# A change to a kernel

A Trainium2 kernel in raw Bass. Each change is traced through the code before it is run; then its result is given, and at the end why.

## The inputs

From the reference program:

~~~python
kernel_name = 'mk_flamingo_gated_d1_seqx_r4_9675d2'
~~~

The reference program's inputs, by name, type and shape:

~~~text
x: float32 [4, 1024, 256]
ctx_768: float32 [4, 64, 192]
mask_BxS2_bk0: bool [4, 64]
g_xattn: float32 [1]
g_ffn: float32 [1]
L0_xattn_ln_x_g: float32 [192]
L0_xattn_ln_x_b: float32 [192]
L0_xattn_ln_l_g: float32 [256]
L0_xattn_ln_l_b: float32 [256]
L0_xattn_qn_g: float32 [64]
L0_xattn_kn_g: float32 [64]
L0_xattn_Wq: float32 [256, 256]
L0_xattn_Wkv: float32 [512, 192]
L0_xattn_Wlkv: float32 [512, 256]
L0_xattn_Wo: float32 [256, 256]
L0_xattn_bo: float32 [256]
L0_ffn_w_router: float32 [256, 8]
L0_ffn_w1: float32 [8, 256, 1024]
L0_ffn_b1: float32 [8, 1024]
L0_ffn_w2: float32 [8, 1024, 256]
L0_ffn_b2: float32 [8, 256]
~~~

## The kernel

This version passes the check below. Parts that the changes do not touch are left out, as marked.

~~~python
from contextlib import ExitStack
import concourse.bass as bass
from concourse import mybir
F32 = mybir.dt.float32
F32R = mybir.dt.float32r
BF16 = mybir.dt.bfloat16
I32 = mybir.dt.int32
U8 = mybir.dt.uint8
ALU = mybir.AluOpType
ACT = mybir.ActivationFunctionType
AX = mybir.AxisListType.X
P = 128
def flamingo_gated_layer(nc, x, ctx_768, mask, g_xattn, g_ffn, ln_x_g, ln_x_b, ln_l_g, ln_l_b, qn_g, kn_g,
                         Wq, Wkv, Wlkv, Wo, bo, w_router, w1, b1, w2, b2, out):
    B, S, D = x.shape
# ... lines 16 to 18 left out
    NE = w_router.shape[1]
    HID = w1.shape[2]
    T = S // P
    NT = T + 1
    EC = D // P
    PAIRS = H // 2
    PC = 3 * P
    HALF = S // 2
    HT = T // 2
    KT = NT
    WINDOWS = PAIRS * B
    UNITS = 2 * KT
    GROUPS = UNITS // 2
    NG = WINDOWS * GROUPS
    TILES = WINDOWS * NT
    RING = 4
    LEAD = 7
    BLOCK = 32
    EPS, RMS_EPS = 1e-5, 1e-8
    SCALE = float(DH) ** -0.5
    SAFE = 60.0
    TM = 256
    MH = TM // P
    NTOK = B * S
    REGION = NTOK + TM
    ROW = D + 2
# ... lines 45 to 51 stand in the diff
        pad_at = persistent.enter_context(nc.sbuf_tensor("pad_at", [P, NE], I32))
        tile_count = persistent.enter_context(nc.sbuf_tensor("tile_count", [P, 1], I32))
        tile_row = persistent.enter_context(nc.sbuf_tensor("tile_row", [P, NTILES], I32))
        tile_switch = persistent.enter_context(nc.sbuf_tensor("tile_switch", [P, NTILES], I32))
        b1_raw = persistent.enter_context(nc.sbuf_tensor("b1_raw", [P, HC], F32))
        b2_raw = persistent.enter_context(nc.sbuf_tensor("b2_raw", [P, D], F32))
        ident = persistent.enter_context(nc.sbuf_tensor("ident", [P, P], F32))
        lnf = persistent.enter_context(nc.sbuf_tensor("lnf", [P, 2, HALF], F32))
        xr = persistent.enter_context(nc.sbuf_tensor("xr", [P, T, D], F32))
        xn = persistent.enter_context(nc.sbuf_tensor("xn", [P, T, D], F32))
        Q1 = persistent.enter_context(nc.sbuf_tensor("Q1", [P, H, S], F32R))
        K1 = persistent.enter_context(nc.sbuf_tensor("K1", [P, H, S + P], F32R))
        flat = lambda a: a[:].rearrange("p a b -> p (a b)")
        xrow = flat(lnf)[:, 0:MH * ROW].rearrange("p (m r) -> p m r", m=MH)
        x_loaded = persistent.enter_context(nc.semaphore("x_loaded"))
        w1_raw = flat(xr).rearrange("p (c h) -> p c h", c=EC)
        w2_raw = flat(xn).rearrange("p (c d) -> p c d", c=HC)
        w1_hi, w1_lo = (flat(Q1)[:, k * EC * HID:(k + 1) * EC * HID].rearrange("p (c h) -> p c h", c=EC) for k in range(2))
        w2_hi, w2_lo = (flat(K1)[:, k * HC * D:(k + 1) * HC * D].rearrange("p (c d) -> p c d", c=HC) for k in range(2))
        w1_parts = [tuple(w[:, :, k * HID // 2:(k + 1) * HID // 2] for w in (w1_raw, w1_hi, w1_lo)) for k in range(2)]
        w2_parts = [tuple(w[:, k * HC // 2:(k + 1) * HC // 2, :] for w in (w2_raw, w2_hi, w2_lo)) for k in range(2)]
        with ExitStack() as ctx:
            def sb(name, shape, dt=F32):
                return ctx.enter_context(nc.sbuf_tensor(name, shape, dt))
            def sem(name):
                return ctx.enter_context(nc.semaphore(name))
            w_hi = sb("w_hi", [P, EC, PAIRS * PC], F32R)
            w_lo = sb("w_lo", [P, EC, PAIRS * PC], F32R)
            wo = sb("wo", [P, EC, D])
# ... lines 81 to 96 left out
            bo_row = sb("bo_row", [P, D])
            tbo = sb("tbo", [P, D])
            shift = sb("shift", [P, 1])
            minus_half = sb("minus_half", [P, 16])
            iota_i = sb("iota_i", [P, 16], I32)
# ... lines 102 to 112 left out
            xb = sb("xb", [P, 2, T, D])
            ln_hi = sb("ln_hi", [P, EC, S], F32R)
            ln_lo = sb("ln_lo", [P, EC, S], F32R)
# ... lines 116 to 124 left out
            p_ring = sb("p_ring", [P, RING, S])
            o_sb = sb("o_sb", [P, 2, HALF])
            den = sb("den", [P, S])
            den_inv = sb("den_inv", [P, HALF // BLOCK])
            att = sb("att", [P, PAIRS, S])
            yT = sb("yT", [P, EC, S])
# ... lines 131 to 151 left out
            slot_i = sb("slot_i", [P, 2, T], I32)
            tiles_i = sb("tiles_i", [P, NE], I32)
            tiles = sb("tiles", [P, NE])
            ends = sb("ends", [P, NE])
            jump = sb("jump", [P, NE])
            tile_i = sb("tile_i", [P, NTILES], I32)
# ... lines 158 to 207 left out
            den_step = sem("den_step")
            den_ready = sem("den_ready")
            att_ready = sem("att_ready")
            o_done = sem("o_done")
            x2_stored = sem("x2_stored")
            st2_ready = sem("st2_ready")
            mv2_ready = sem("mv2_ready")
            var2_ready = sem("var2_ready")
            rstd2_ready = sem("rstd2_ready")
            y_ready = sem("y_ready")
            y2_ready = sem("y2_ready")
            yT_done = sem("yT_done")
            logits_done = sem("logits_done")
            route = sem("route")
            ez_ready = sem("ez_ready")
            chosen_ready = sem("chosen_ready")
            rank_done = sem("rank_done")
            base_ready = sem("base_ready")
# ... lines 226 to 232 stand in the diff
            first_cut = sem("first_cut")
            pads_known = sem("pads_known")
            rows_known = sem("rows_known")
            pads_filled = sem("pads_filled")
            passed = sem("passed")
            NCONST = 16
            NPOOL = 16
            ROUTE = 19
            CUTS = 6
            block = ctx.enter_context(nc.Block())
            def tile_at(g):
                c = g + LEAD
                return c if NT <= c < TILES else None
            def turned_at(g):
                c = g + LEAD - 1
                return c if NT <= c < TILES else None
            def mid_uses(w, i):
                b = w // 2
# ... lines 251 to 278 left out
                        yield g % 2, name
                for n, name in enumerate(tail_uses):
                    yield n % 2, name
            bank_of, before = {}, {}
            for k, name in bank_uses():
                bank_of[name] = k
                before[name] = sum(bank_of[other] == k for other in before)
            def bank(name):
                return psF[bank_of[name]]
            def wait_bank_free(pe, name):
                if before[name] > 0:
                    pe.wait_ge(bank_read[bank_of[name]], before[name])
            def wait_bank_read(eng, name):
                eng.wait_ge(bank_read[bank_of[name]], before[name] + 1)
            def load_sequence(sp, b):
                sp.dma_start(xr[:], x[b].rearrange("(t p) d -> p t d", p=P)).then_inc(seq_loaded, 16)
                sp.dma_start(cr[:], ctx_768[b]).then_inc(seq_loaded, 16)
                sp.dma_start(mask_u8[:], mask[b:b + 1].rearrange("a s -> s a")).then_inc(seq_loaded, 16)
# ... lines 297 to 303 stand in the diff
            def turned_heads(c):
                f, t = divmod(c, NT)
                n = P if t < T else SC
                ps = bank(("tile", c))
                return ps[:, 0:n], ps[:, P:P + n], f % 2, slice(t * P, t * P + n), t < T
            def norm_group(i):
                if i == 4:
                    return lnf[:, 0, 0:2 * SC].rearrange("p (c n) -> p c n", c=2), lc_hi[:, :, 0:SC], lc_lo[:, :, 0:SC]
                hb, c = divmod(i, EC)
                cols = slice(hb * HALF, (hb + 1) * HALF)
                return lnf[:, i % 2, :], ln_hi[:, c, cols], ln_lo[:, c, cols]
            def weight_groups():
                for c in range(EC):
                    for pair in range(PAIRS):
                        cols = slice(pair * PC, (pair + 1) * PC)
                        yield psS[c][:, pair, 0:PC], w_hi[:, c, cols], w_lo[:, c, cols]
                for c in range(2):
                    yield psO[c][:], wc_hi[:, c, :], wc_lo[:, c, :]
            @block.sync
            def _(sp):
                load_sequence(sp, 0)
                sp.dma_start(wst_q, Wq.rearrange("(b p) e -> p b e", p=P)).then_inc(weights_loaded, 16)
                sp.dma_start(wst_l, Wlkv.rearrange("(b p) e -> p b e", p=P)).then_inc(weights_loaded, 16)
                sp.dma_start(wst_c[:, :, 0:DC], Wkv.rearrange("(b p) e -> p b e", p=P)).then_inc(weights_loaded, 16)
                sp.dma_start(wst_o, Wo.rearrange("(b p) e -> p b e", p=P)).then_inc(weights_loaded, 16)
                sp.wait_ge(pool_const, 2)
                column = lambda v: v.rearrange("(d a) -> d a", a=1)
                wide = lambda v: v.rearrange("(a d) -> a d", a=1)
                for dst, src in (
                    (gl[:], ln_l_g.rearrange("(c p) -> p c", p=P)), (bl[:], ln_l_b.rearrange("(c p) -> p c", p=P)),
                    (gx[:, 0:1], column(ln_x_g[0:P])), (bx[:, 0:1], column(ln_x_b[0:P])),
                    (gx[0:DC - P, 1:2], column(ln_x_g[P:DC])), (bx[0:DC - P, 1:2], column(ln_x_b[P:DC])),
                    (qg[0:DH, :], column(qn_g)), (qg[DH:P, :], column(qn_g)),
                    (kg[0:DH, :], column(kn_g)), (kg[DH:P, :], column(kn_g)),
                    (qg_row[:], wide(qn_g).to_broadcast([P, DH])), (kg_row[:], wide(kn_g).to_broadcast([P, DH])),
                    (gate_raw[:, 0:1], wide(g_xattn).to_broadcast([P, 1])),
                    (gate_raw[:, 1:2], wide(g_ffn).to_broadcast([P, 1])),
                    (bo_row[:], wide(bo).to_broadcast([P, D])),
                    (router[:], w_router.rearrange("(c p) e -> p c e", p=P)),
                ):
# ... lines 344 to 352 stand in the diff
                    sp.wait_ge(mask_ready, b)
                    load_sequence(sp, b)
                    if b >= 2:
                        store_tokens(sp, b - 2)
                sp.wait_ge(xn_ready, B * 3)
                sp.wait_ge(xb_ready, B * 2)
                sp.dma_start(w1_raw, w1[0].rearrange("(c p) h -> p c h", p=P)).then_inc(raw_loaded, 16)
                sp.wait_ge(xT_done, B * 5)
                sp.dma_start(w2_raw, w2[0].rearrange("(c p) d -> p c d", p=P)).then_inc(raw_loaded, 16)
                store_tokens(sp, B - 2)
                store_tokens(sp, B - 1)
                sp.wait_ge(pads_known, 1)
                for e in range(NE):
                    at = sp.value_load(pad_at[0:1, e:e + 1], min_val=0, max_val=NE * REGION - TM)
                    sp.dma_start(routed[bass.ds(at, TM)].rearrange("(m p) r -> p m r", p=P), pad_rows[:]).then_inc(pads_filled, 16)
                sp.wait_ge(pads_filled, 16 * NE)
                sp.wait_ge(rows_known, 1)
                row = sp.value_load(tile_row[0:1, 0:1], min_val=0, max_val=NE * REGION - TM)
# ... lines 371 to 377 stand in the diff
                for a, value in ((gx, 0.0), (bx, 0.0), (ident, 0.0), (tri, 1.0), (ones, 1.0), (minus_half, -0.5), (pad_rows, 0.0),
                                 (var_in, 1.0), (base, 0.0)):
                    pool.memset(a[:], value).then_inc(pool_const, 1)
                pool.wait_ge(pool_const, 4)
                pool.affine_select(out=ident[:], in_=ident[:], compare_op=ALU.not_equal, fill=1.0, base=0,
                                   pattern=[[-1, P]], channel_multiplier=1).then_inc(ident_ready, 1)
                pool.affine_select(out=tri[:], in_=tri[:], compare_op=ALU.is_gt, fill=0.0, base=0,
                                   pattern=[[1, P]], channel_multiplier=-1).then_inc(ident_ready, 1)
                for a, value in ((wst_c[:, :, DC:2 * P], 0.0), (cn[:, DC:2 * P], 0.0), (lc_hi[:, :, SC:P], 0.0), (lc_lo[:, :, SC:P], 0.0),
                                 (K1[:, :, S + SC:S + P], 0.0), (V[:], 1.0)):
                    pool.memset(a if a.dtype == F32 else a.bitcast(F32), value).then_inc(pool_const, 1)
                pool.wait_ge(pool_const, NPOOL - 1)
                pool.memset(V[SC:P, T:2 * KT:KT, :], 0.0).then_inc(pool_const, 1)
                pool.wait_ge(pool_const, NPOOL)
                pool.iota(iota_i[:, 0:8], [[1, 8]], base=0, channel_multiplier=0).then_inc(iota_done, 1)
                pool.iota(iota_i[:, 8:16], [[P, 8]], base=0, channel_multiplier=1).then_inc(iota_done, 1)
                pool.iota(tile_i[:], [[1, NTILES]], base=0, channel_multiplier=0).then_inc(iota_done, 1)
                pool.engine_nop().then_inc(zero_ready, 1)
# ... lines 396 to 407 left out
                def residual(b, half):
                    if half == 0:
                        pool.wait_ge(seq_loaded, b * 48 + 48)
                        if b >= 2:
                            pool.wait_ge(x2_stored, (b - 1) * 16)
                            pool.wait_ge(y_ready, (b - 1) * T)
                    t = slice(half * HT, (half + 1) * HT)
                    pool.tensor_tensor(xb[:, b % 2, t, :], xr[:, t, :], tbo[:].unsqueeze(1).to_broadcast([P, HT, D]),
                                       ALU.add).then_inc(xb_ready, 1)
                def scatter(b, part):
# ... lines 418 to 420 left out
                    for t in range(part * 2, part * 2 + 2):
                        for k in range(2):
                            pool.indirect_dma_start(routed, bass.IndirectOffsetOnAxis(ap=slot_i[:, k, t:t + 1], axis=0),
                                                    rows[k][:, t, :], None,
                                                    bounds_check=NE * REGION - 1).then_inc(scattered, 16)
                def second_rows(b):
                    pool.wait_ge(y_ready, b * T + T)
                    pool.tensor_copy(rows[1][:, :, 0:D], rows[0][:, :, 0:D]).then_inc(y2_ready, 1)
# ... lines 429 to 459 left out
            def _(act):
# ... lines 461 to 561 left out
                act.activation(rows[1][:, :, 0:D], rows[0][:, :, 0:D], ACT.Copy).then_inc(y2_ready, 1)
                act.wait_ge(raw_loaded, 64)
                for raw, hi, _ in w1_parts + w2_parts:
                    act.activation(hi, raw, ACT.Copy).then_inc(first_hi_ready, 1)
            @block.vector
            def _(dve):
# ... lines 568 to 573 left out
                def norm_variance(b):
# ... lines 575 to 579 left out
                    dve.tensor_scalar(var_in[:, 0:T], mv[:, 0:T, 1], 1.0 + EPS, EPS * EPS, ALU.mult, ALU.add)
                    dve.tensor_scalar(var_in[0:SC, T:NT], mv[0:SC, T, 1:2], EPS, None, ALU.add).then_inc(var_ready, 1)
                def norm_rows(b, part):
                    if part == 0:
# ... lines 584 to 586 left out
                        dve.tensor_scalar(cn[:, 0:DC], cr[:], mv[0:SC, T, 0:1], rstd[0:SC, T:NT], ALU.subtract,
                                          ALU.mult).then_inc(xn_ready, 1)
                    for t in range(part * HT, part * HT + HT):
                        ins = dve.tensor_scalar(xn[:, t, :], xr[:, t, :], mv[:, t, 0:1], rstd[:, t:t + 1], ALU.subtract, ALU.mult)
                    ins.then_inc(xn_ready, 1)
                def mask_to_bias(b):
                    m = mask_bias[:, b % 2:b % 2 + 1]
                    dve.tensor_scalar(m, mask_u8[:], 3e38, -3e38, ALU.mult, ALU.add).then_inc(mask_cut, 1)
# ... lines 595 to 600 left out
                def mean_squares(c):
# ... lines 602 to 605 left out
                    dve.tensor_reduce(ss[0:p, c % 2, h], sq[0:p, c % 2, n].rearrange("p (h d) -> p h d", d=DH),
                                      AX, ALU.add).then_inc(ss_ready, 1)
                    dve.wait_ge(ss_ready, c + 1)
                    dve.tensor_scalar(ssm[0:p, c % 2, h], ss[0:p, c % 2, h], 1.0 / DH, RMS_EPS * RMS_EPS, ALU.mult,
                                      ALU.max).then_inc(ssm_ready, 1)
                def scale_heads(c):
# ... lines 612 to 616 left out
                    dve.tensor_tensor(
                        qkd[0:p, c % 2, n].rearrange("p (h d) -> p h d", d=DH),
                        bank(("tile", c))[0:p, n].rearrange("p (h d) -> p h d", d=DH),
                        rr[0:p, c % 2, h].unsqueeze(2).to_broadcast([p, heads, DH]), ALU.mult).then_inc(qkd_ready, 1)
                def heads_lo(c):
                    q_src, k_src, f, cols, with_q = turned_heads(c)
                    dve.wait_ge(qk_hi_ready, c + 1)
                    if with_q:
                        dve.scalar_tensor_tensor(out=q_lo[:, f, cols], in0=q_src, scalar=gqk[:, 0:1],
                                                 in1=q_hi[:, f, cols].bitcast(F32), op0=ALU.mult, op1=ALU.subtract)
# ... lines 627 to 633 left out
                def quotients(k, odd):
# ... lines 635 to 648 left out
                    dve.tensor_tensor(att[v, pair, n * HALF:(n + 1) * HALF], o_sb[v, odd, :], den[v, cols],
                                      ALU.mult).then_inc(att_ready, 1)
                def residual(b, q):
# ... lines 652 to 654 left out
                    for n in range(2):
                        xt = xb[:, b % 2, 2 * q + n, :]
                        ins = dve.scalar_tensor_tensor(out=xt, in0=bank(name)[:, n * D:(n + 1) * D], scalar=gate[:, 0:1], in1=xt,
                                                       op0=ALU.mult, op1=ALU.add)
                    ins.then_inc(bank_read[bank_of[name]], 1)
                def second_stats(b, q):
                    wait_bank_read(dve, ("out", b, q))
                    for t in (2 * q, 2 * q + 1):
                        dve.bn_stats(st2[:, t, :], xb[:, b % 2, t, :]).then_inc(st2_ready, 1)
                def second_variance(b):
# ... lines 665 to 669 left out
                    dve.tensor_scalar(var2[:], mv2[:, :, 1], EPS, None, ALU.add).then_inc(var2_ready, 1)
                def normed_rows(b, part):
                    if part == 0:
                        dve.wait_ge(rstd2_ready, b + 1)
                    for t in range(part * HT, part * HT + HT):
                        dve.tensor_scalar(rows[0][:, t, 0:D], xb[:, b % 2, t, :], mv2[:, t, 0:1], rstd2[:, t:t + 1], ALU.subtract,
                                          ALU.mult).then_inc(y_ready, 1)
# ... lines 677 to 693 left out
                def router_softmax(b):
                    then_step = stepper(b, 2)
                    dve.wait_ge(ez_ready, b + 1)
                    then_step(dve.tensor_reduce(psum_[:], pe_[:], AX, ALU.add))
                    then_step(dve.reciprocal(psum_[:], psum_[:]))
                    then_step(dve.tensor_tensor(prob[:], pe_[:], wide(psum_[:]), ALU.mult))
                def router_largest(b, k):
# ... lines 701 to 703 left out
                    then_step(dve.scalar_tensor_tensor(out=cand[:], in0=eq[:], scalar=-float(NE), in1=experts, op0=ALU.mult,
                                                       op1=ALU.add))
                    then_step(dve.tensor_reduce(pick[:, k, :], cand[:], AX, ALU.min))
                    then_step(dve.tensor_tensor(hot[:, k], cand[:], wide(pick[:, k, :]), ALU.is_equal))
                    if k == 0:
                        then_step(dve.scalar_tensor_tensor(out=prob2[:], in0=hot[:, 0], scalar=-2.0, in1=prob[:], op0=ALU.mult,
                                                           op1=ALU.add))
                def router_rows(b):
                    then_step = stepper(b, 16)
                    dve.tensor_tensor(chosen[:].rearrange("p (t e) -> p t e", t=T), hot[:, 0], hot[:, 1],
                                      ALU.add).then_inc(chosen_ready, 1)
                    for k in range(2):
                        dve.tensor_scalar(rows[k][:, :, D:D + 1].rearrange("p t a -> p (t a)"), token_id[:], 0.0, None, ALU.add)
                        ins = dve.tensor_scalar(rows[k][:, :, D + 1:D + 2].rearrange("p t a -> p (t a)"), top[:, k, :], gate[:, 1:2],
                                                None, ALU.mult)
                    then_step(ins)
                    dve.tensor_scalar(token_id[:], token_id[:], float(S), None, ALU.add)
                def router_slots(b):
# ... lines 722 to 724 left out
                    for t in range(T):
                        dve.tensor_tensor(base[:, t + 1, :], base[:, t, :], bank(name)[:, D + t * NE:D + (t + 1) * NE],
                                          ALU.add).then_inc(base_ready, 1)
                        dve.wait_ge(base_ready, b * (T + 2) + (t + 1))
                    dve.tensor_tensor(slot[:], bank(name)[:, 0:T * NE].rearrange("p (t e) -> p t e", t=T), base[:, 0:T, :],
                                      ALU.add).then_inc(bank_read[bank_of[name]], 1)
                    wait_bank_read(dve, name)
                    then_step(dve.tensor_tensor(slot[:], slot[:], region0[:].unsqueeze(1).to_broadcast([P, T, NE]), ALU.add))
                    then_step(dve.tensor_tensor(slot_hot[:], hot[:], slot[:].unsqueeze(1).to_broadcast([P, 2, T, NE]), ALU.mult))
                    dve.tensor_reduce(slot_f[:], slot_hot[:], AX, ALU.add).then_inc(base_ready, 1)
# ... lines 735 to 746 left out
                dve.tensor_scalar(region0[:], iota_i[:, 0:8], float(REGION), None, ALU.mult).then_inc(dve_const, 1)
                for n, (src, hi, lo) in enumerate(weight_groups()):
                    dve.wait_ge(w_hi_ready, n + 1)
                    dve.tensor_tensor(lo, src, hi.bitcast(F32), ALU.subtract).then_inc(w_ready, 1)
                norm_rows(0, 0)
                norm_rows(0, 1)
                dve.wait_ge(consts_loaded, 16 * NCONST)
                dve.tensor_tensor(qg_row[:], qg_row[:], kg_row[:], ALU.mult).then_inc(dve_const, 1)
                dve.scalar_tensor_tensor(out=gqk[:], in0=qg[:], scalar=SCALE, in1=kg[:], op0=ALU.mult,
                                         op1=ALU.mult).then_inc(dve_const, 1)
                dve.wait_ge(dve_const, 2)
                dve.tensor_reduce(shift[:], qg_row[:], AX, ALU.max, apply_absolute_value=True).then_inc(dve_const, 1)
                dve.wait_ge(gate_ready, 1)
                dve.tensor_scalar(tbo[:], bo_row[:], gate[:, 0:1], None, ALU.mult).then_inc(dve_const, 1)
                dve.wait_ge(dve_const, 4)
                dve.tensor_scalar(shift[:], shift[:], -SCALE * DH, SAFE, ALU.mult, ALU.add).then_inc(dve_const, 1)
                dve.wait_ge(dve_const, 6)
# ... lines 764 to 770 stand in the diff
                for i in range(5):
                    norm_lo(0, i)
                for c in range(NT + 1):
                    if c < NT:
                        mean_squares(c)
                    if c >= 1:
                        heads_lo(c - 1)
                    if c < NT:
                        scale_heads(c)
                for g in range(NG):
                    w, i = divmod(g, GROUPS)
                    b = w // 2
                    even, past, more = w % 2 == 0, b >= 1, b + 1 < B
                    if not even and past and i == 0:
                        router_logits(b - 1)
                    if not even and past and i == 1:
                        router_softmax(b - 1)
                    if not even and past and i == 5:
# ... lines 789 to 858 left out
                dve.tensor_tensor(pad_at[:], count, region0[:], ALU.add).then_inc(pads_known, 1)
                then_plan(dve.tensor_scalar(tiles_i[:], count, float(TM - 1), None, ALU.add))
                then_plan(dve.tensor_scalar(tiles_i[:], tiles_i[:], TM.bit_length() - 1, None, ALU.arith_shift_right))
                then_plan(dve.tensor_scalar(tiles[:], tiles_i[:], 1.0, None, ALU.max))
                dve.tensor_scalar(jump[:], tiles[:], -float(TM), float(REGION), ALU.mult, ALU.add)
                then_plan(dve.tensor_copy(ends[:, 0:1], tiles[:, 0:1]))
                for e in range(1, NE):
                    then_plan(dve.tensor_tensor(ends[:, e:e + 1], ends[:, e - 1:e], tiles[:, e:e + 1], ALU.add))
                then_plan(dve.tensor_tensor(begun[:], wide_e(tile_id[:]), wide_t(ends[:]), ALU.is_ge))
                then_plan(dve.tensor_tensor(jumped[:], begun[:], wide_t(jump[:]), ALU.mult))
                then_plan(dve.tensor_reduce(row_f[:], jumped[:], AX, ALU.add))
                then_plan(dve.scalar_tensor_tensor(out=row_f[:], in0=tile_id[:], scalar=float(TM), in1=row_f[:], op0=ALU.mult,
                                                   op1=ALU.add))
                dve.tensor_copy(tile_row[:], row_f[:]).then_inc(rows_known, 1)
                dve.tensor_reduce(expert_f[:], begun[:, :, 0:NE - 1], AX, ALU.add)
                then_plan(dve.tensor_scalar(tile_id[:], tile_id[:], 1.0, None, ALU.add))
                then_plan(dve.tensor_tensor(begun[:], wide_e(tile_id[:]), wide_t(ends[:]), ALU.is_equal))
                then_plan(dve.tensor_reduce(last_f[:], begun[:, :, 0:NE - 1], AX, ALU.add))
                dve.tensor_copy(tile_count[:], ends[:, NE - 1:NE])
                then_plan(dve.scalar_tensor_tensor(out=tile_switch[:], in0=expert_f[:], scalar=1.0, in1=last_f[:], op0=ALU.add,
                                                   op1=ALU.mult))
                for k, (raw, hi, lo) in enumerate(w1_parts + w2_parts):
                    dve.wait_ge(first_hi_ready, k + 1)
                    dve.tensor_tensor(lo, raw, hi.bitcast(F32), ALU.subtract).then_inc(first_cut, 1)
            @block.tensor
            def _(pe):
# ... lines 885 to 896 left out
                for c in range(EC):
                    for j in range(2):
                        turned.append((psF[1][:, c * D + j * P:c * D + (j + 1) * P], wst_o[:, j, c * P:(c + 1) * P], 6))
                for n, (dst, src, part) in enumerate(turned):
                    ins = pe.transpose(dst, src, ident[:])
                    if n + 1 == len(turned) or turned[n + 1][2] != part:
                        ins.then_inc(wT_done, 1)
                def passes(o, parts):
                    for n, (l, r) in enumerate(parts):
                        ins = pe.matmul(o, l, r, start=(n == 0), stop=(n == len(parts) - 1))
                    return ins
                def turn_norm(b, i):
                    name = ("norm", b, i)
                    wait_bank_free(pe, name)
                    if i < 4:
                        hb, c = divmod(i, EC)
                        pe.wait_ge(xn_ready, b * 3 + (hb + 2))
                        for t in range(HT):
                            ins = pe.transpose(bank(name)[:, t * P:(t + 1) * P], xn[:, hb * HT + t, c * P:(c + 1) * P], ident[:])
                    else:
                        pe.wait_ge(xn_ready, b * 3 + 1)
                        for c in range(2):
                            ins = pe.transpose(bank(name)[:, c * SC:(c + 1) * SC], cn[:, c * P:(c + 1) * P], ident[0:SC, 0:SC])
# ... lines 920 to 941 left out
                def turn_heads(c):
                    p, first = (P, 0) if c % NT < T else (SC, 1)
                    pe.wait_ge(qkd_ready, c + 1)
                    for j in range(first, 2):
                        ins = pe.transpose(bank(("tile", c))[:, j * P:j * P + p], qkd[0:p, c % 2, j * P:(j + 1) * P], ident[0:p, 0:p])
                    ins.then_inc(qkT_done, 1)
                def turn_rows(b, j):
# ... lines 949 to 952 left out
                    for t in range(HT):
                        ins = pe.transpose(bank(name)[:, t * P:(t + 1) * P], rows[0][:, hb * HT + t, c * P:(c + 1) * P], ident[:])
# ... lines 955 to 963 left out
                def ranks(b):
# ... lines 965 to 968 left out
                    pe.matmul(bank(name)[:, D:D + T * NE], ones[:], chosen[:], start=True, stop=True).then_inc(rank_done, 1)
                def project_out(b, q):
# ... lines 971 to 973 left out
                    for n in range(2):
                        t = 2 * q + n
                        ins = passes(bank(name)[:, n * D:(n + 1) * D], [(att[:, c, t * P:(t + 1) * P], wo[:, c, :]) for c in range(EC)])
# ... lines 977 to 1024 left out
                    w, i = divmod(g, GROUPS)
                    for u in (2 * g, 2 * g + 1):
                        scores(u)
                    if i != 5:
                        tile_steps(g)
                    if g >= 1:
                        values(2 * g - 2)
                    if i == 5:
                        tile_steps(g)
                    for name in mid_uses(w, i):
                        use(name)
                    if g >= 1:
                        values(2 * g - 1)
                    for name in late_uses(w, i):
                        use(name)
                values(2 * NG - 2)
                values(2 * NG - 1)
                for name in tail_uses:
# ... lines 1043 to 1050 stand in the diff
    TM = MH * P
    REGION = routed.shape[0] // NE
    NTOK = REGION - TM
    NQ = HC // 2
    tile_count, tile_row, tile_switch = plan
    b1_raw, b2_raw, w1_raw, w2_raw = raw
    w1_parts, w2_parts = parts
    (w1_hi, w1_lo), (w2_hi, w2_lo) = cut_weights
    NTILES = tile_row.shape[1]
    with ExitStack() as ctx:
        def sb(name, shape, dt=F32):
            return ctx.enter_context(nc.sbuf_tensor(name, shape, dt))
        def sem(name):
            return ctx.enter_context(nc.semaphore(name))
        b1_col = sb("b1_col", [P, HC])
        b2_row = sb("b2_row", [P, D])
        xT_hi = sb("xT_hi", [P, EC, TM], F32R)
        xT_lo = sb("xT_lo", [P, EC, TM], F32R)
        g32 = sb("g32", [P, 2, 2 * TM])
        g_hi = sb("g_hi", [P, HC, TM], F32R)
# ... lines 1071 to 1077 stand in the diff
        psX = ctx.enter_context(nc.psum_tensor("psX", [P, EC, TM], F32))
        psY = [ctx.enter_context(nc.psum_tensor(f"psY{i}", [P, 512], F32)) for i in range(MH)]
        xT_done = sem("xT_done2")
        meta_taken = sem("meta_taken")
        meta_moved = sem("meta_moved")
        xT_hi_ready = sem("xT_hi_ready")
        xT_ready = sem("xT_ready")
        raw_loaded = sem("raw_loaded2")
        w_hi_ready = sem("w_hi_ready2")
        w1_ready = sem("w1_ready")
        w2_ready = sem("w2_ready")
        w_cut = sem("w_cut")
        b1_taken = sem("b1_taken")
        h_done = sem("h_done")
        gelu_done = sem("gelu_done")
        g_hi_ready = sem("g_hi_ready")
        g_ready = sem("g_ready")
# ... lines 1095 to 1103 stand in the diff
            return eng.value_load(tile_switch[0:1, bass.ds(t, 1)], min_val=0, max_val=NE - 1)
        def count_of(eng):
            return eng.value_load(tile_count[0:1, 0:1], min_val=1, max_val=NTILES)
        block = ctx.enter_context(nc.Block())
        @block.sync
        def _(sp):
            def load(t):
                row = sp.value_load(tile_row[0:1, bass.ds(t, 1)], min_val=0, max_val=NE * REGION - TM)
                sp.wait_ge(xT_done, t + 1)
                sp.wait_ge(meta_taken, t + 1)
                sp.dma_start(xrow, routed[bass.ds(row, TM)].rearrange("(m p) r -> p m r", p=P)).then_inc(x_loaded, 16)
            tiles = count_of(sp)
            with sp.Fori(1, NTILES) as t, sp.If(t < tiles):
# ... lines 1117 to 1134 stand in the diff
            load_expert(1)
            tiles = count_of(pool)
            with pool.Fori(0, NTILES) as t, pool.If(t < tiles):
                expert = next_expert(pool, t)
# ... lines 1139 to 1148 stand in the diff
                        pool.sem_inc(passed, 1)
                        pool.wait_ge(w2_ready, t * 2 + 4)
                        pool.sem_inc(passed, 1)
                        pool.wait_ge(w_cut, expert + 1)
# ... lines 1153 to 1158 stand in the diff
            act.sem_inc(w_hi_ready, PARTS)
            def turned_hi(t):
                act.wait_ge(xT_done, t + 2)
                act.activation(xT_hi[:], psX[:], ACT.Copy).then_inc(xT_hi_ready, 1)
            act.activation(b1_col[:], b1_raw[:], ACT.Copy).then_inc(b1_taken, 1)
            turned_hi(0)
            act.wait_ge(b1_taken, 1)
            tiles = count_of(act)
            with act.Fori(0, NTILES) as t, act.If(t < tiles):
                for c in range(HC):
                    q = c // 2
                    if c % 2 == 0:
                        act.wait_ge(h_done, t * HC + (c + 2))
                        act.wait_ge(g_ready, t * NQ + (q - 1 + NQ))
                    act.activation(g32[:, q % 2, (c % 2) * TM:(c % 2 + 1) * TM], psH[q][:, (c % 2) * TM:(c % 2 + 1) * TM],
                                   ACT.Gelu_apprx_tanh, bias=b1_col[:, c:c + 1]).then_inc(gelu_done, 1)
                with act.If(t + 1 < tiles):
                    turned_hi(t + 1)
                expert = next_expert(act, t)
                with act.If(expert > 0):
                    act.wait_ge(raw_loaded, expert * 64)
                    for raw, hi, _ in w1_parts:
                        act.activation(hi, raw, ACT.Copy).then_inc(w_hi_ready, 1)
                    act.wait_ge(gelu_done, t * HC + 2 * HC)
                    act.sem_inc(passed, 1)
                    act.activation(b1_col[:], b1_raw[:], ACT.Copy).then_inc(b1_taken, 1)
                    act.wait_ge(y_done, t * MH + MH)
                    for raw, hi, _ in w2_parts:
# ... lines 1187 to 1195 stand in the diff
            dve.sem_inc(g_ready, NQ)
            dve.sem_inc(y_read, 1)
            def turned_lo(t):
                dve.wait_ge(xT_hi_ready, t + 1)
                dve.tensor_tensor(xT_lo[:], psX[:], xT_hi[:].bitcast(F32), ALU.subtract).then_inc(xT_ready, 1)
            def take_meta(t):
                dve.wait_ge(x_loaded, t * 16 + 16)
                dve.tensor_copy(meta_next[:], xrow[:, :, D:ROW]).then_inc(meta_taken, 1)
            def cut(parts, first, ready):
                for k, (raw, hi, lo) in enumerate(parts):
                    dve.wait_ge(w_hi_ready, first + (k + 1))
                    dve.tensor_tensor(lo, raw, hi.bitcast(F32), ALU.subtract).then_inc(ready, 1)
            def results(t):
                for m in range(MH):
# ... lines 1210 to 1226 stand in the diff
                for q in range(NQ):
                    dve.wait_ge(gelu_done, t * HC + (2 * q + 2 + HC))
                    g = g32[:, q % 2, :].rearrange("p (c n) -> p c n", c=2)
                    dve.tensor_copy(g_hi[:, 2 * q:2 * q + 2, :], g).then_inc(g_hi_ready, 1)
                    dve.wait_ge(g_hi_ready, t * NQ + (q + 1))
                    dve.tensor_tensor(g_lo[:, 2 * q:2 * q + 2, :], g, g_hi[:, 2 * q:2 * q + 2, :].bitcast(F32),
                                      ALU.subtract).then_inc(g_ready, 1)
                dve.wait_ge(meta_taken, t + 2)
                dve.tensor_copy(meta_now[:], meta_next[:]).then_inc(meta_moved, 1)
                dve.wait_ge(meta_moved, t + 1)
                dve.sem_inc(passed, 1)
                with dve.If(t + 1 < tiles):
                    turned_lo(t + 1)
                    take_meta(t + 1)
                expert = next_expert(dve, t)
                with dve.If(expert > 0):
                    cut(w1_parts, expert * PARTS, w1_ready)
                    results(t)
                    dve.tensor_copy(b2_row[:], b2_raw[:]).then_inc(w_cut, 1)
                    cut(w2_parts, expert * PARTS + len(w1_parts), w2_ready)
                    dve.wait_ge(w_cut, expert + 1)
                    dve.sem_inc(passed, 1)
                with dve.Else():
                    dve.sem_inc(w1_ready, 2)
                    dve.sem_inc(w2_ready, 2)
                    results(t)
        @block.tensor
        def _(pe):
            pe.sem_inc(xT_done, 1)
            def turn(t):
                pe.wait_ge(x_loaded, t * 16 + 16)
                for c in range(EC):
                    for m in range(MH):
                        ins = pe.transpose(psX[:, c, m * P:(m + 1) * P], xrow[:, m, c * P:(c + 1) * P], ident[:])
                ins.then_inc(xT_done, 1)
            def first_layer(t):
                pe.wait_ge(xT_ready, t + 1)
                for c in range(HC):
# ... lines 1265 to 1269 left out
                    o = psH[q][:, (c % 2) * TM:(c % 2 + 1) * TM]
                    f = slice(c * P, (c + 1) * P)
                    parts = [p for k in range(EC) for p in ((w1_hi[:, k, f], xT_hi[:, k, :]), (w1_hi[:, k, f], xT_lo[:, k, :]),
                                                            (w1_lo[:, k, f], xT_hi[:, k, :]))]
                    for n, (l, r) in enumerate(parts):
                        ins = pe.matmul(o, l, r, start=(n == 0), stop=(n == len(parts) - 1))
                    ins.then_inc(h_done, 1)
            def second_layer(t):
                pe.wait_ge(y_read, t + 1)
                for q in range(NQ):
# ... lines 1280 to 1282 left out
                    for m in range(MH):
                        cols = slice(m * P, (m + 1) * P)
                        for c in (2 * q, 2 * q + 1):
                            for n, (l, r) in enumerate(((g_hi, w2_hi), (g_hi, w2_lo), (g_lo, w2_hi))):
                                ins = pe.matmul(psY[m][:, 0:D], l[:, c, cols], r[:, c, :], start=(c == 0 and n == 0),
# ... lines 1288 to 1291 left out
            tiles = count_of(pe)
            with pe.Fori(0, NTILES) as t, pe.If(t < tiles):
                first_layer(t)
                with pe.If(t + 1 < tiles):
# ... lines 1296 to 1300 left out
def kernel(**inputs):
# ... lines 1302 to 1306 left out
    for name in _INS:
        a = np.ascontiguousarray(inputs[name])
        arrays[f"in_{name}"] = a
        args.append(nc.dram_tensor(f"in_{name}", a.shape, mybir.dt.from_np(a.dtype), kind="ExternalInput").ap())
    shape = inputs["x"].shape
    out = nc.dram_tensor("out", shape, F32, kind="ExternalOutput").ap()
# ... lines 1313 to 1315 left out
~~~

## The check

Each version is built for the chip and then run in the instruction-level simulator with its race detector on. The run must end, and the outputs must be finite and agree with the reference within bounds. A version can fail by a data race, a semaphore race, a deadlock, NaN or inf, wrong values, a read of memory that it has not written, or a refusal by the build. The simulator fills memory that was never written with NaN and refuses most reads of bytes that still belong to an earlier tile.

## Change 1, to the kernel above

~~~diff
--- before.py
+++ after.py
@@ -45,7 +45,6 @@
     HC = HID // P
     NTILES = 2 * NTOK // TM + NE - 1
     routed = nc.dram_tensor("routed", (NE * REGION, ROW), F32).ap()
-    total = nc.dram_tensor("total", (NTOK + TM, D), F32).ap()
     persistent = ExitStack()
     with persistent, nc.allow_non_contiguous_dma(reason="columns of parameters, a few bytes each"):
         pad_rows = persistent.enter_context(nc.sbuf_tensor("pad_rows", [P, MH, ROW], F32))
@@ -226,7 +225,6 @@
             plan_ready = sem("plan_ready")
             slots_ready = sem("slots_ready")
             scattered = sem("scattered")
-            dump_zeroed = sem("dump_zeroed")
             zero_ready = sem("zero_ready")
             raw_loaded = sem("raw_loaded")
             first_hi_ready = sem("first_hi_ready")
@@ -297,7 +295,7 @@
             def store_tokens(sp, b):
                 for q in (2, 3):
                     wait_bank_read(sp, ("out", b, q))
-                sp.dma_start(total[b * S:(b + 1) * S].rearrange("(t p) d -> p t d", p=P), xb[:, b % 2]).then_inc(x2_stored, 16)
+                sp.dma_start(out[b].rearrange("(t p) d -> p t d", p=P), xb[:, b % 2]).then_inc(x2_stored, 16)
             def value_slots(c, p):
                 f, t = divmod(c, NT)
                 return V[0:p, (f % 2) * KT + t, :].rearrange("p (s d) -> p s d", s=3)[:, 0:3:2, :]
@@ -344,9 +342,6 @@
                     sp.dma_start(dst, src).then_inc(consts_loaded, 16)
                 sp.dma_start(b1_raw[:], b1[0].rearrange("(c p) -> p c", p=P)).then_inc(raw_loaded, 16)
                 sp.dma_start(b2_raw[:], b2[0:1].to_broadcast([P, D])).then_inc(raw_loaded, 16)
-                sp.wait_ge(zero_ready, 1)
-                sp.dma_start(total[NTOK:NTOK + TM].rearrange("(t p) d -> p t d", p=P),
-                             pad_rows[:, :, 0:D]).then_inc(dump_zeroed, 16)
                 for b in range(1, B):
                     sp.wait_ge(xn_ready, b * 3)
                     sp.wait_ge(xb_ready, b * 2)
@@ -371,7 +366,6 @@
                 sp.wait_ge(scattered, B * (32 * T))
                 sp.dma_start(xrow, routed[bass.ds(row, TM)].rearrange("(m p) r -> p m r", p=P)).then_inc(x_loaded, 16)
                 sp.wait_ge(x2_stored, 16 * B)
-                sp.wait_ge(dump_zeroed, 16)
                 sp.wait_ge(raw_loaded, 64)
             @block.gpsimd
             def _(pool):
@@ -764,7 +758,6 @@
                 dve.tensor_scalar(shift[:], shift[:], 0.0, None, ALU.min).then_inc(dve_const, 1)
                 dve.wait_ge(dve_const, 7)
                 dve.wait_ge(zero_ready, 1)
-                dve.wait_ge(dump_zeroed, 16)
                 dve.tensor_scalar(pad_rows[:, :, D:D + 1].rearrange("p m a -> p (m a)"), iota_i[:, 8:8 + MH],
                                   float(NTOK), None, ALU.add).then_inc(dve_const, 1)
                 mask_to_bias(0)
@@ -1043,8 +1036,8 @@
                     use(name)
         experts_phase(nc, (tile_count, tile_row, tile_switch), pad_rows, ident,
                       xrow, x_loaded, (b1_raw, b2_raw, w1_raw, w2_raw), ((w1_hi, w1_lo), (w2_hi, w2_lo)), (w1_parts, w2_parts),
-                      w1, b1, w2, b2, routed, total, out)
-def experts_phase(nc, plan, pad_rows, ident, xrow, x_loaded, raw, cut_weights, parts, w1, b1, w2, b2, routed, total, out):
+                      w1, b1, w2, b2, routed, out)
+def experts_phase(nc, plan, pad_rows, ident, xrow, x_loaded, raw, cut_weights, parts, w1, b1, w2, b2, routed, out):
     NE, D, HID = w1.shape
     EC, HC = D // P, HID // P
     MH, ROW = pad_rows.shape[1:]
@@ -1071,7 +1064,9 @@
         g_lo = sb("g_lo", [P, HC, TM], F32R)
         meta_next = sb("meta_next", [P, MH, 2])
         meta_now = sb("meta_now", [P, MH, 2])
-        token_i = sb("token_i", [P, MH], I32)
+        token_now = sb("token_now", [P, MH], I32)
+        token_next = sb("token_next", [P, MH], I32)
+        x_rows = sb("x_rows", [P, MH, D])
         y1 = sb("y1", [P, MH, D])
         y_out = sb("y_out", [P, MH, D])
         psH = [ctx.enter_context(nc.psum_tensor(f"psH{i}", [P, 2 * TM], F32)) for i in range(NQ)]
@@ -1095,9 +1090,11 @@
         y_done = sem("y_done")
         y_read = sem("y_read")
         y_ready = sem("y_ready2")
-        added = sem("added")
-        rows_free = sem("rows_free")
-        out_stored = sem("out_stored")
+        x_rows_zeroed = sem("x_rows_zeroed")
+        token_ready = sem("token_ready")
+        gathered = sem("gathered")
+        stored = sem("stored")
+        out_rows = out.rearrange("b s d -> (b s) d")
         passed = sem("passed2")
         PARTS = len(w1_parts) + len(w2_parts)
         def next_expert(eng, t):
@@ -1117,18 +1114,22 @@
                 load(t)
             sp.wait_ge(x_loaded, tiles * 16)
             sp.sem_inc(passed, 1)
-            sp.wait_ge(added, tiles * 32)
-            half = NTOK // 2
-            sp.dma_start(out.rearrange("b s d -> (b s) d")[0:half], total[0:half]).then_inc(out_stored, 16)
-            sp.wait_ge(out_stored, 32)
         @block.gpsimd
         def _(pool):
-            pool.sem_inc(rows_free, 1)
+            pool.memset(x_rows[:], 0.0).then_inc(x_rows_zeroed, 1)
+            def gather_rows():
+                for m in range(MH):
+                    pool.indirect_dma_start(x_rows[:, m, :], None, out_rows,
+                                            bass.IndirectOffsetOnAxis(ap=token_next[:, m:m + 1], axis=0),
+                                            bounds_check=NTOK - 1, oob_is_err=False).then_inc(gathered, 16)
             def load_expert(e):
                 pool.dma_start(w1_raw, w1[bass.ds(e, 1)].rearrange("a (c p) h -> p (a c) h", p=P)).then_inc(raw_loaded, 16)
                 pool.dma_start(w2_raw, w2[bass.ds(e, 1)].rearrange("a (c p) d -> p (a c) d", p=P)).then_inc(raw_loaded, 16)
                 pool.dma_start(b1_raw[:], b1[bass.ds(e, 1)].rearrange("a (c p) -> p (a c)", p=P)).then_inc(raw_loaded, 16)
                 pool.dma_start(b2_raw[:], b2[bass.ds(e, 1)].to_broadcast([P, D])).then_inc(raw_loaded, 16)
+            pool.wait_ge(x_rows_zeroed, 1)
+            pool.wait_ge(token_ready, 1)
+            gather_rows()
             pool.wait_ge(w_cut, 1)
             pool.wait_ge(b1_taken, 1)
             pool.wait_ge(x_loaded, 32)
@@ -1139,10 +1140,11 @@
                 pool.wait_ge(y_ready, t + 1)
                 pool.sem_inc(passed, 1)
                 for m in range(MH):
-                    pool.indirect_dma_start(total, bass.IndirectOffsetOnAxis(ap=token_i[:, m:m + 1], axis=0), y_out[:, m, :],
-                                            None, bounds_check=NTOK + TM - 1, compute_op=ALU.add).then_inc(added, 16)
-                pool.wait_ge(added, t * 32 + 32)
-                pool.sem_inc(rows_free, 1)
+                    pool.indirect_dma_start(out_rows, bass.IndirectOffsetOnAxis(ap=token_now[:, m:m + 1], axis=0), y_out[:, m, :],
+                                            None, bounds_check=NTOK - 1, oob_is_err=False).then_inc(stored, 16)
+                pool.wait_ge(stored, t * 32 + 32)
+                pool.sem_inc(passed, 1)
+                gather_rows()
                 with pool.If(expert > 0):
                     with pool.If(expert < NE - 1):
                         pool.wait_ge(w1_ready, t * 2 + 4)
@@ -1153,6 +1155,7 @@
                         pool.wait_ge(b1_taken, expert + 1)
                         pool.sem_inc(passed, 1)
                         load_expert(nc.s_assert_within(expert + 1, 0, NE - 1, skip_runtime_bounds_check_because="the If around it holds it"))
+            pool.wait_ge(gathered, tiles * 32 + 32)
         @block.scalar
         def _(act):
             act.sem_inc(gelu_done, HC)
@@ -1187,9 +1190,6 @@
                         act.activation(hi, raw, ACT.Copy).then_inc(w_hi_ready, 1)
                     act.wait_ge(b1_taken, expert + 1)
                     act.sem_inc(passed, 1)
-            act.wait_ge(added, tiles * 32)
-            half = NTOK // 2
-            act.dma_start(out.rearrange("b s d -> (b s) d")[half:NTOK], total[half:NTOK]).then_inc(out_stored, 16)
         @block.vector
         def _(dve):
             dve.sem_inc(meta_taken, 1)
@@ -1210,17 +1210,22 @@
                     dve.wait_ge(y_done, t * MH + (m + 1))
                     ins = dve.tensor_tensor(y1[:, m, :], psY[m][:, 0:D], b2_row[:], ALU.add)
                 ins.then_inc(y_read, 1)
-                dve.wait_ge(rows_free, t + 1)
-                dve.tensor_copy(token_i[:], meta_now[:, :, 0])
+                dve.wait_ge(gathered, t * 32 + 32)
+                dve.tensor_copy(token_now[:], meta_now[:, :, 0])
+                dve.tensor_copy(token_next[:], meta_next[:, :, 0])
                 dve.wait_ge(y_read, t + 2)
                 for m in range(MH):
-                    ins = dve.tensor_scalar(y_out[:, m, :], y1[:, m, :], meta_now[:, m, 1:2], None, ALU.mult)
+                    ins = dve.scalar_tensor_tensor(out=y_out[:, m, :], in0=y1[:, m, :], scalar=meta_now[:, m, 1:2],
+                                                   in1=x_rows[:, m, :], op0=ALU.mult, op1=ALU.add)
                 ins.then_inc(y_ready, 1)
             dve.sem_inc(w1_ready, 2)
             dve.sem_inc(w2_ready, 2)
             dve.tensor_copy(b2_row[:], b2_raw[:]).then_inc(w_cut, 1)
             turned_lo(0)
             take_meta(0)
+            dve.wait_ge(meta_taken, 2)
+            dve.tensor_copy(token_next[:], meta_next[:, :, 0]).then_inc(token_ready, 1)
+            dve.wait_ge(token_ready, 1)
             dve.wait_ge(w_cut, 1)
             tiles = count_of(dve)
             with dve.Fori(0, NTILES) as t, dve.If(t < tiles):
~~~

### Trace

1. Hunks in order.
- `total` (DRAM) is removed.
- `dump_zeroed` is removed, with its DMA and its waits on sync and vector.
- `store_tokens` now writes `out[b]`.
- The `experts_phase` signature loses `total`.
- SBUF: `token_i` becomes `token_now` and `token_next`; `x_rows` [P, MH, D] is added.
- Semaphores `added`, `rows_free`, `out_stored` go; `x_rows_zeroed`, `token_ready`, `gathered`, `stored` come; `out_rows` is a view of `out`.
- Sync and scalar lose the final copies from `total` to `out`.
- GpSimd zeroes `x_rows`, gathers rows, then per tile scatters `y_out` without accumulate and gathers again.
- Vector's `results` waits on `gathered`, writes both token tiles, and adds `x_rows` in `scalar_tensor_tensor`. Its prologue fills `token_next`.

2. Removed waits. Did `dump_zeroed` protect anything else? It held vector's write of column D of `pad_rows` until the DMA had read the tile. That DMA is gone. The memset is still ordered by `dve.wait_ge(zero_ready, 1)`, and the later reader waits `pads_known`. No name `added`, `rows_free` or `out_stored` remains in the printed lines.

3. Does phase one finish `out` before the first gather? Each `store_tokens(sp, b)` covers `out[b]`, B stores in all, and `sp.wait_ge(x2_stored, 16 * B)` stands at the end of sync's body, whose block closes before `experts_phase` opens its own. Every row 0 to NTOK-1 is written.

4. Pad tokens. Column D of `pad_rows` is `iota_i[:, 8:8 + MH]` plus NTOK, so pads name NTOK to NTOK+255. With `bounds_check=NTOK - 1, oob_is_err=False` they are outside the bound on both gather and scatter. Could an untouched `x_rows` row be NaN? `pool.memset(x_rows[:], 0.0)` is waited for by `x_rows_zeroed` before the first gather, so such a row holds zero or an older finite row, and its result is not stored.

5. Sharing of `gathered` and `stored`. Trip t=0: the prologue gather brings `gathered` to 32; vector waits 0*32+32. After `y_ready` 1, the two scatters bring `stored` to 32, pool waits 32, and the second gather raises `gathered` to 64. Trip t=3: vector waits 128, made of four pairs; the fifth pair is issued only after `y_ready` 4, which follows vector's wait. No later gather can fill an earlier count. Last trip: one surplus gather runs, and `pool.wait_ge(gathered, tiles * 32 + 32)` matches it.

6. DRAM order on `out`. A token can appear for two experts, in different tiles. Gather t+1 is issued only after `pool.wait_ge(stored, t * 32 + 32)`, the full count for both scatters. The Trainium skill says that the completion semaphore, not the queue, orders two DMAs; here the semaphore is used. The two halves of one tile hold different tokens of one expert, so their rows are disjoint.

7. Buffer reuse. Does vector overwrite `y_out`, `token_now` or `token_next` while pool's DMAs read them? For t=1 vector first waits `gathered` 64, which needs gather 1 complete, itself issued after `stored` 32. So scatters 0 and gather 1 have read all three. `x_rows` is rewritten by gather t+1 only after `y_ready` t+1, raised by the last reader. The token copies precede that instruction on vector's in-order queue, so pool sees them.

8. Deadlock. Prologue: pool waits `token_ready`, raised after `take_meta(0)`, which needs `x_loaded` 16 from phase one. `meta_taken` starts by `sem_inc` at 1 and reaches 2, so `wait_ge(meta_taken, 2)` passes. In the loop, gather t+1 precedes the expert waits, so vector's `gathered` wait never needs a later weight load. No cycle is seen.

9. Operands. `scalar_tensor_tensor` takes SBUF `y1`, SBUF `x_rows` and a [P, 1] float scalar, all starting at partition 0. `token_next` is int32, written by a converting copy as `token_i` was. `x_rows` adds MH*D*4 bytes per partition, with D=256 (2*P from EC's two halves of the transposed `Wo`) 2 KiB; the phase-one tiles under `ctx` are closed by then, so growth is small.

10. The new read `dve.tensor_copy(token_next[:], meta_next[:, :, 0])` in `results(t)`: who wrote `meta_next` last, and which wait covers it? Trip t=0 with tiles=3: `dve.wait_ge(meta_taken, 2)` covers `take_meta(0)`; `meta_now` is copied and `meta_moved` waited. Then `take_meta(1)` runs `dve.tensor_copy(meta_next[:], xrow[:, :, D:ROW]).then_inc(meta_taken, 1)`, bringing `meta_taken` to 3. The content is the right one, tile 1's tokens. Then `results(0)` follows with no wait for `meta_taken` 3.

11. Does another wait close it? Between write and read vector waits on `y_done` 1 and 2 and on `gathered` 32. `gathered` 32 comes from the prologue. `y_done` comes from the second layer of tile 0, whose printed `pe.wait_ge(y_read, t + 1)` needs 1, already given by `sem_inc`; nothing printed makes it wait for `take_meta(1)` (its lines 1280 to 1282 are left out). With `expert > 0` the `w_hi_ready` waits in `cut` come from scalar, which waits on `raw_loaded`, not on `meta_taken`. `dve.wait_ge(y_read, t + 2)` follows vector's later instructions but stands after the read. `meta_taken` t+3 is first waited for in the next trip.

12. Does queue order suffice? The Trainium skill warns that the drain between Vector operations does not make a same-engine read-after-write safe, and that a semaphore or one intervening operation removed the staleness measured. Two `y1` additions stand in between, so on silicon the value is probably current; a detector working from semaphores still finds no edge. The prologue has that edge for the same pair: `dve.wait_ge(meta_taken, 2)` before its `token_next` copy. In `results`, `y1` and `meta_now` likewise get a wait before their reading.

13. Weighing. Cross-engine and DRAM orders close by `stored` and `gathered`; values are right if all is timely. The one open place is vector's read of `meta_next` in `results(t)` after `take_meta(t + 1)`, on every trip but the last. Forecast: a reported race between these two vector accesses, the doubt being whether the intervening additions satisfy the detector.

Verdict before the run: it fails with a data race (chance of passing: 39 in 100).

### Result

The version failed with a data race.

~~~text
RaceCondition: Single-core race (core 0)
READ(meta_next) without proper synchronization with prior op WRITE(meta_next) which is DVE instruction #980, but this READ is only synchronized with DVE instructions through #978.
Prior Instruction I-7014 : DVE TensorCopy wait:S[x_loaded]>=R[DVE_tmp_7011] out=[dt.float32@meta_next_set:[[4, 128], [1, 4]]] in=[dt.float32@lnf_set+256:[[1024, 128], [258, 2], [1, 2]]]  update:S[meta_taken]++1
Current Instruction I-7092 : DVE TensorCopy out=[dt.int32@token_next_set:[[2, 128], [1, 2]]] in=[dt.float32@meta_next_set:[[4, 128], [2, 2]]] 
~~~

## Trying a fix

Steps 10 to 12 found this fault. The WRITE, I-7014 (#980), is the `meta_next` copy in `take_meta(t + 1)`; the READ, I-7092, is the `token_next` copy in `results(t)`, covered only through #978. The missing wait is `meta_taken` t+3, available only where the branch takes another tile.

~~~diff
--- before.py
+++ after.py
@@ -1244,4 +1244,6 @@
                     turned_lo(t + 1)
                     take_meta(t + 1)
+                    dve.wait_ge(meta_taken, t + 3)
+                    dve.sem_inc(passed, 1)
                 expert = next_expert(dve, t)
                 with dve.If(expert > 0):
~~~

`meta_taken` starts at 1, `take_meta(0)` makes it 2 and `take_meta(t + 1)` makes it t+3, so the wait covers the write before either call of `results(t)`. On the last trip the branch is skipped, and the earlier wait for t+2 covers the read without a deadlock. The next overwrite follows `meta_moved` t+2, raised after that read. The wait is followed by `passed`, as at other branch ends. The remaining risk is a later fault in the indirect DMAs that this race hid. Chance of passing: 87 in 100.

The patched version passed the check.

The run confirms that the wait for t+3, with its `passed` increment, passes the check; the increment was not tested alone, and the patched version was not run on a chip. The patch cures the missing order and keeps all of the change. By the counts, the wait could also stand just before the `token_next` copy, under the same `t + 1 < tiles` condition; that placement was not run.

## Why change 1 failed

The deciding rule, from the race message and the Trainium skill's VectorE page, is that program order on Vector does not order a read after a write. Before the change, `token_i` came from `meta_now`, and `meta_next` was read only behind a wait that covered its last write. That page also reports that one intervening operation removed the stale read it measured. At least three stand here: the two `y1` additions and the `token_now` copy. On that evidence a stale value is not expected on a chip. It is an observation and not an ordering to build on: the same page says that AWS's compiler treats a same-engine read after a write as needing a semaphore.

The trace in hindsight. Steps 10 and 11 decided it, and they hold.

The result settles step 13's doubt: intervening operations do not satisfy the detector. Step 11 rested partly on the left-out lines of `second_layer` and said so; the message confirms that no edge reached the write. The simulator's pass of the patched version supports steps 5 to 8 for the checker. The trace named no second fault, and none showed.

To carry over. When a change makes a Vector instruction read a tile that an earlier Vector instruction writes, look for a wait before the read that needs the increment of that write, or one ordered after it. A wait that only an earlier increment satisfies does not cover the read.
